# A change to a kernel

A Trainium2 kernel in raw Bass. Each change is traced through the code before it is run; then its result is given, and at the end why.

## The inputs

The reference program's inputs, by name, type and shape:

~~~text
x: float32 [4, 512, 512]
ctx_512: float32 [4, 512, 128]
mask_SxS2_bk1: bool [512, 512]
mask_BxS2_bf0: bool [4, 512]
L0_xattn_Wq: float32 [128, 128]
L0_xattn_bq: float32 [128]
L0_xattn_Wk: float32 [128, 128]
L0_xattn_bk: float32 [128]
L0_ffn_router_w: float32 [512, 8]
L0_ffn_gate_up_w: float32 [8, 512, 512]
L0_ffn_down_w: float32 [8, 256, 512]
L0_ffn_shared_gate_w: float32 [512, 256]
L0_ffn_shared_up_w: float32 [512, 256]
L0_ffn_shared_down_w: float32 [256, 512]
~~~

## The kernel

This version passes the check below. Parts that the changes do not touch are left out, as marked.

~~~python
import numpy as np
import concourse.bass as bass
from concourse import mybir
from contextlib import ExitStack
P = 128
B, S, D, H = 4, 512, 512, 128
T = B * S
TILES = T // P
RT = S // P
KC = D // P
E, K, I = 8, 2, 256
IC = I // P
SHARED = 0
CH = 2
ROUTED = (K * T + E * (P - 1)) // P
# ... lines 16 to 18 left out
BIG = 3e38
MASKED = -1e30
SCRATCH = 2048
XS = 4
X2S = 6
TS = 3
LAG = 2
AHEAD = 2
ROW = D + E
# ... lines 28 to 33 stand in the diff
    ALU, ACT, X = mybir.AluOpType, mybir.ActivationFunctionType, mybir.AxisListType.X
    x_t = x.rearrange("b (r p) d -> (b r) p d", p=P)
    out_t = out.rearrange("(t p) d -> t p d", p=P)
    xn_dram = nc.dram_tensor("xn_rows", (T, ROW), f32, kind="Internal").ap()
    xn_t = xn_dram.rearrange("(t p) d -> t p d", p=P)
    stack = ExitStack()
    with stack:
        def sem(name):
            return stack.enter_context(nc.semaphore(name))
        def sems(name, n=XS):
            return [sem(f"{name}{i}") for i in range(n)]
# ... lines 45 to 48 left out
        def new(name, shape, dt=f32):
            offset = top_of[0]
            top_of[0] = (offset + int(np.prod(shape[1:])) * size[dt] + 31) // 32 * 32
            assert top_of[0] <= nc.sbuf_usable_end
            return at(offset, name, shape, dt)
# ... lines 54 to 70 left out
        xn = at(gu_lo_at + 7 * 4096, "xn", [P, XS, D])
# ... lines 72 to 86 left out
        x2 = new("x2", [P, X2S, D])
        xin_at = here()
        xin = new("xin", [P, XS, D])
        new("xg_end", [P, XS * E])
        y = at(x2_at, "y", [P, XS, D])
        xg = at(xin_at, "xg", [P, XS, ROW])
        arena = [x2_at + XS * D * 4]
        def old(name, shape, dt=f32):
            offset = arena[0]
            arena[0] = (offset + int(np.prod(shape[1:])) * size[dt] + 31) // 32 * 32
            assert arena[0] <= xin_at + XS * D * 4
            return at(offset, name, shape, dt)
# ... lines 99 to 105 stand in the diff
        amap = at(both2_at, "amap", [P, 2, ROUTED])
        tok = at(both2_at + 320, "tok", [P, ROUTED])
        hole = at(both2_at + 480, "hole", [P, ROUTED])
        place = old("place", [P, TILES, E])
        other = at(arena[0], "other", [P, XS - 1, ROUTED])
        cmp = old("cmp", [P, E, TILES])
        ecmp = old("ecmp", [P, ROUTED, E], bf16)
        G = old("G", [P, NC, ROUTED], bf16)
        R = old("R", [P, NC, 2, ROUTED], bf16)
        OB = [at(x_hi_at + 2048, "OB0", [P, NC // 4, P], bf16), at(x_lo_at + 2048, "OB1", [P, NC // 4, P], bf16)]
        ident = new("ident", [P, P])
        ones = new("ones", [P, P], bf16)
        triangle = new("triangle", [P, P], bf16)
        iotap = new("iotap", [P, P], bf16)
# ... lines 120 to 126 stand in the diff
        jexpert = new("jexpert", [P, ROUTED], i32)
        jgather = new("jgather", [P, ROUTED], i32)
        jscatter = new("jscatter", [P, ROUTED], i32)
        jneed = new("jneed", [P, XS - 1, ROUTED], i32)
        efl = new("efl", [P, ROUTED])
        ohs = at(x_bf_at + 1024, "ohs", [P, (TILES + 2) * E], bf16)
        p8 = at(x_bf_at + 1024 + 288, "p8", [P, TILES, E])
        top = new("top", [P, K, TILES])
        best = new("best", [P, TILES])
        pexp = new("pexp", [P, TILES, E])
        slot = new("slot", [P, NC], i32)
        job = new("job", [P, NC], i32)
        row = new("row", [P, NC], i32)
# ... lines 140 to 144 left out
        rw = new("rw", [P, KC, E])
        rw_hi = new("rw_hi", [P, KC, E], f32r)
# ... lines 147 to 152 stand in the diff
        rstd = new("rstd", [P, XS, 2])
        nmr = new("nmr", [P, XS])
# ... lines 155 to 159 left out
        zeros = at(x2_at + (X2S - 1) * D * 4, "zeros", [P, D])
        qT = qkT[:, 0:T]
        kT = qkT[:, T:2 * T]
        bank = [stack.enter_context(nc.psum_tensor(f"bank{i}", [P, 512], f32)) for i in range(8)]
        ps_score = bank[0:2]
        ps_xT = bank[2:4]
        ps_hT = bank[5]
        ps_wT = bank[3]
        ps_ctxT = bank[4]
        ps_proj = bank[5:7]
        ps_logit = bank[7][:, 0:TILES * E]
# ... lines 171 to 179 stand in the diff
        ld_w, ld_b, ld_ctx0, ld_ctx, ld_mask, ld_rw = (
            sem("ld_w"), sem("ld_b"), sem("ld_ctx0"), sem("ld_ctx"), sem("ld_mask"), sem("ld_rw"))
        ld_x, ld_st, st_xn, st_y = sems("ld_x"), sems("ld_st", 3), sems("st_xn"), sems("st_y", X2S)
        gt_xg, add_y = sems("gt_xg"), sems("add_y")
        st_trash, st_p8 = sem("st_trash"), sem("st_p8")
        c_ident, c_half, c_table, zero_s = sem("c_ident"), sem("c_half"), sem("c_table"), sem("zero_s")
        hi_s, lo_s, rwhi_s, rwlo_s = sem("hi_s"), sem("lo_s"), sem("rwhi_s"), sem("rwlo_s")
        bq_ready, wT_ps, wT_ready, ctxT_ps, ctxT_ready, proj_ps, proj_ready = (
            sem("bq_ready"), sem("wT_ps"), sem("wT_ready"), sem("ctxT_ps"), sem("ctxT_ready"), sem("proj_ps"),
            sem("proj_ready"))
        pen_ready, pen_s = sem("pen_ready"), sem("pen_s")
        score_ps, raw_s, max_s, nbias_s, exp_s, rinv_s, x2_s = (
            sem("score_ps"), sem("raw_s"), sem("max_s"), sem("nbias_s"), sem("exp_s"), sem("rinv_s"), sem("x2_s"))
        bn1_s, bn2_s, mv1_s, mv2_s, ve_s, rstd_s, nmr_s, xn_s = (
            sem("bn1_s"), sem("bn2_s"), sem("mv1_s"), sem("mv2_s"), sem("ve_s"), sem("rstd_s"), sem("nmr_s"), sem("xn_s"))
        xT_ps, xhi_s, xbf_s, xlo_s, logit_ps = (
            sem("xT_ps"), sem("xhi_s"), sem("xbf_s"), sem("xlo_s"), sem("logit_ps"))
# ... lines 197 to 204 stand in the diff
        gu_src = gate_up_w.rearrange("e (k p) f -> e p k f", p=P)
        dn_src = down_w.rearrange("e (k p) d -> e p k d", p=P)
        def third(pair, c):
            place, i = c // 3, c % 3
            return pair[0][:, place, CH * i:CH * (i + 1), :] if i < 2 else pair[1][:, place]
        def chunks(s):
            return range(2 * s, 2 * s + 2) if s < 6 else range(s + 6, s + 7) if s < TILES - 1 else range(0)
        def stored_xn(t):
            return 16 * (t // XS + 1)
        def stored_y(t):
            return 16 * (t // X2S + 1)
        @block.sync
        def _(sp):
            ctx_rows = ctx.rearrange("b (r p) h -> p (b r) h", p=P)
            sp.dma_start(wqk[:, 0, :], wq).then_inc(ld_w, 16)
            sp.dma_start(wqk[:, 1, :], wk).then_inc(ld_w, 16)
            sp.dma_start(ctx_in[:, 0:RT], ctx_rows[:, 0:RT]).then_inc(ld_ctx0, 16)
            sp.dma_start(xin[:, 0, :], x_t[0]).then_inc(ld_x[0], 16)
            sp.dma_start(ctx_in[:, RT:], ctx_rows[:, RT:]).then_inc(ld_ctx, 16)
            for t in range(1, AHEAD):
                sp.dma_start(xin[:, t, :], x_t[t]).then_inc(ld_x[t], 16)
# ... lines 226 to 229 left out
            sp.dma_start(stage[:, 2], sd_w.rearrange("(k p) d -> p k d", p=P)).then_inc(ld_st[2], 16)
            for t in range(AHEAD, XS):
                sp.dma_start(xin[:, t, :], x_t[t]).then_inc(ld_x[t], 16)
            def weights(c):
                expert, i = c // 3 - 1, c % 3
                sp.wait_ge(lo_s, c - 2)
                src = gu_src[expert, :, CH * i:CH * (i + 1), :] if i < 2 else dn_src[expert]
                sp.dma_start(stage[:, i], src).then_inc(ld_st[i], 16)
            def x_load(t):
                sp.wait_ge(x2_s, t - XS + 1)
                sp.dma_start(xin[:, t % XS, :], x_t[t]).then_inc(ld_x[t % XS], 16)
            def xn_store(t):
                sp.wait_ge(xn_s, t + 1)
                sp.dma_start(xn_t[t][:, 0:D], xn[:, t % XS, :]).then_inc(st_xn[t % XS], 16)
            def y_store(t):
                sp.wait_ge(y_s, t + 1)
                sp.dma_start(out_t[t], x2[:, t % X2S, :]).then_inc(st_y[t % X2S], 16)
            for s in range(TILES):
                for c in chunks(s)[0:1]:
# ... lines 249 to 266 stand in the diff
            def then(ins):
                steps[0] += 1
                ins.then_inc(pool_step, 1)
                pool.wait_ge(pool_step, steps[0])
            g = nc.gpsimd
            def iota(dst, pattern, base_, mult):
                return g.iota(dst, pattern=pattern, base=base_, channel_multiplier=mult,
                              allow_small_or_imprecise_dtypes=True)
# ... lines 275 to 280 stand in the diff
                g.tensor_scalar(ve[:, r, first:end], mv[:, r, first:end, 1], EPS, None, ALU.add).then_inc(ve_s, 1)
                pool.wait_ge(ve_s, number)
                g.tensor_tensor(rstd[:, r, first:end], ve[:, r, first:end], mhalf[:, first:end], ALU.pow).then_inc(rstd_s, 1)
            def first_inv_std(t):
                pool.wait_ge(mv1_s, t + 1)
                inv_std((t - AHEAD) % XS, 1, 2, t + 1)
            def pair_inv_std(s):
                if s + AHEAD < TILES:
                    pool.wait_ge(mv1_s, s + AHEAD + 1)
# ... lines 290 to 297 stand in the diff
                g.tensor_tensor(pen[:, t % XS, :], mask_pen[:, t % RT, :], kpad_pen[:, t // RT, :],
                                ALU.add).then_inc(pen_s, 1)
            def low_part(c):
                pool.wait_ge(hi_s, c + 1)
                g.tensor_tensor(third((gu_lo, dn_lo), c), stage[:, c % 3], third((gu_hi, dn_hi), c).bitcast(f32),
                                ALU.subtract).then_inc(lo_s, 1)
# ... lines 304 to 307 left out
            first_inv_std(1)
            g.memset(zeros[:], 0.0).then_inc(zero_s, 1)
# ... lines 310 to 316 stand in the diff
                    low_part(c)
                pair_inv_std(s)
                for c in chunks(s)[1:]:
                    low_part(c)
                if s == 4:
                    iota(idx8[:], [[-1, E]], E, 0)
# ... lines 323 to 333 left out
                if s == 7:
                    g.memset(ones[:], 1.0)
# ... lines 336 to 352 stand in the diff
                    pool.wait_ge(table_s, 1)
                else:
                    pool.wait_ge(h_s, n - XS + 1)
                g.indirect_dma_start(
                    out=xg[:, r, :], out_offset=None, in_=xn_dram,
                    in_offset=bass.IndirectOffsetOnAxis(ap=jgather[:, n - TILES:n - TILES + 1], axis=0),
                    bounds_check=T - 1).then_inc(gt_xg[r], 16)
            def needed(n, d):
                return pool.value_load(jneed[0:1, d - 1, n - TILES:n - TILES + 1], min_val=16,
                                       max_val=16 * (ROUTED // XS + 1))
            def scatter(n):
                r, turn = n % XS, (n - TILES) // XS
                first = n < TILES + 2 * XS - 1
                need = [] if first else [needed(n, d) for d in range(1, XS)]
                pool.wait_ge(y_s, n + 1)
                for d in range(1, XS):
                    if not first:
                        pool.wait_ge(add_y[(n - d) % XS], need[d - 1])
                    elif n - d >= TILES:
                        pool.wait_ge(add_y[(n - d) % XS], 16 * ((n - d - TILES) // XS + 1))
                g.indirect_dma_start(
                    out=out, out_offset=bass.IndirectOffsetOnAxis(ap=jscatter[:, n - TILES:n - TILES + 1], axis=0),
                    in_=y[:, r, :], in_offset=None, bounds_check=T + XS * P - 1, compute_op=ALU.add).then_inc(add_y[r], 16)
            for t in range(TILES - XS, TILES):
                pool.wait_ge(st_xn[t % XS], stored_xn(t))
# ... lines 378 to 384 stand in the diff
            pool.wait_ge(st_trash, 16)
            pool.wait_ge(scatter_s, 1)
            pool.wait_ge(need_s, XS - 1)
            for n in range(TILES, JOBS):
# ... lines 389 to 394 stand in the diff
        def _(act):
            a = nc.scalar
# ... lines 397 to 412 left out
            def expo(s):
                act.wait_ge(nbias_s, s + 1)
                a.activation(ps_score[s % 2][:], ps_score[s % 2][:], ACT.Exp, bias=nbias[:, s % XS:s % XS + 1],
                             scale=rstd[:, (s - AHEAD) % XS, 1:2], accum_out=rowsum[:, s % XS:s % XS + 1]).then_inc(exp_s, 1)
            def high_part(c):
                act.wait_ge(ld_st[c % 3], 16 * (c // 3 + (2 if c % 3 < 2 else 1)))
                a.copy(third((gu_hi, dn_hi), c), stage[:, c % 3]).then_inc(hi_s, 1)
            def half_tanh(n):
                act.wait_ge(g_ps, n + 1)
                if n >= 2:
                    act.wait_ge(hT_ps, n - 1)
                a.activation(h[:, n % 2, :], ps_g(n)[:, 0:I], ACT.Tanh, scale=0.5).then_inc(act_s, 1)
# ... lines 425 to 431 left out
            def h_high(n):
                act.wait_ge(hT_ps, n + 1)
                if n >= 2:
                    act.wait_ge(y_ps, n - 1)
                bank_ = ps_hT[:, 0:I].rearrange("p (c t) -> p c t", c=IC)
                a.copy(h_hi[:, n % 2], bank_).then_inc(hhi_s, 1)
                a.copy(h_bf[:, n % 2], bank_).then_inc(hbf_s, 1)
            def chosen_exp(t):
                act.wait_ge(logit_ps, t + 1)
                a.activation(pexp[:, t, :], ps_logit[:, E * t:E * (t + 1)], ACT.Exp, scale=-1.0).then_inc(pexp_s, 1)
            def normal(s):
                act.wait_ge(nmr_s, s + 1)
                if s >= XS:
                    act.wait_ge(st_xn[s % XS], stored_xn(s - XS))
                    act.wait_ge(xT_ps, s - XS + 1)
                a.activation(xn[:, s % XS, :], x2[:, s % X2S, :], ACT.Identity, bias=nmr[:, s % XS:s % XS + 1],
                             scale=rstd[:, s % XS, 0:1]).then_inc(xn_s, 1)
# ... lines 449 to 453 left out
            act.wait_ge(bq_ready, 1)
            projections(0)
# ... lines 456 to 461 stand in the diff
                if s + 1 < B:
                    projections(s + 1)
                if s + 2 < B:
                    ctx_copy(s + 2)
                if j >= 0:
                    half_tanh(j)
                for c in chunks(s):
# ... lines 469 to 511 stand in the diff
            for n in range(TILES, JOBS):
                if n > TILES:
                    h_high(n - 1)
# ... lines 515 to 520 stand in the diff
            v = nc.vector
            def x_stats(t):
                r = (t - AHEAD) % XS
                dve.wait_ge(ld_x[t % XS], 16 * (t // XS + 1))
                v.bn_stats(bn[:, r, 1, :], xin[:, t % XS, :]).then_inc(bn1_s, 1)
            def x_mean(t):
                r = (t - AHEAD) % XS
                dve.wait_ge(bn1_s, t + 1)
                v.bn_aggr(mv[:, r, 1, :], bn[:, r, 1, :]).then_inc(mv1_s, 1)
            def x2_stats(t):
                dve.wait_ge(x2_s, t + 1)
                v.bn_stats(bn[:, t % XS, 0, :], x2[:, t % X2S, :]).then_inc(bn2_s, 1)
            def x2_mean(t):
                dve.wait_ge(bn2_s, t + 1)
                v.bn_aggr(mv[:, t % XS, 0, :], bn[:, t % XS, 0, :]).then_inc(mv2_s, 1)
            def raw_scores(t):
                dve.wait_ge(score_ps, t + 1)
                dve.wait_ge(mv1_s, t + 1)
                v.scalar_tensor_tensor(ps_score[t % 2][:], xin[:, t % XS, :], mv[:, (t - AHEAD) % XS, 1, 0:1],
                                       ps_score[t % 2][:], ALU.subtract, ALU.mult).then_inc(raw_s, 1)
            def mask_and_max(t):
                dve.wait_ge(raw_s, t + 1)
                dve.wait_ge(pen_s, t + 1)
                v.tensor_tensor_reduce(out=ps_score[t % 2][:], in0=ps_score[t % 2][:], in1=pen[:, t % XS, :], scale=1.0,
                                       scalar=MASKED / 2, op0=ALU.add, op1=ALU.max,
                                       accum_out=rowmax[:, t % XS:t % XS + 1]).then_inc(max_s, 1)
# ... lines 547 to 562 left out
            def x_low(n):
                dve.wait_ge(xbf_s, n + 1)
                if n >= TS:
                    dve.wait_ge(g_ps, n - TS + 1)
                    dve.wait_ge(logit_ps, min(n - TS + 1, TILES))
                v.tensor_tensor(x_lo[:, n % TS], rows_T(n), x_hi[:, n % TS].bitcast(f32), ALU.subtract).then_inc(xlo_s, 1)
            def h_low(n):
                dve.wait_ge(hbf_s, n + 1)
                if n >= 2:
                    dve.wait_ge(y_ps, n - 1)
                v.tensor_tensor(h_lo[:, n % 2], ps_hT[:, 0:I].rearrange("p (c t) -> p c t", c=IC),
                                h_hi[:, n % 2].bitcast(f32), ALU.subtract).then_inc(hlo_s, 1)
            def gated_shared(n):
                dve.wait_ge(act_s, n + 1)
                v.scalar_tensor_tensor(h[:, n % 2, :], h[:, n % 2, :], 1.0, ps_g(n)[:, 0:I], ALU.add,
                                       ALU.mult).then_inc(sm_s, 1)
                dve.wait_ge(sm_s, n + 1)
                v.scalar_tensor_tensor(h[:, n % 2, :], ps_g(n)[:, I:2 * I], 0.5, h[:, n % 2, :], ALU.mult,
                                       ALU.mult).then_inc(h_s, 1)
            def y_shared(n):
                dve.wait_ge(y_ps, n + 1)
                dve.wait_ge(xn_s, n + 1)
                v.tensor_tensor(x2[:, n % X2S, :], ps_y(n)[:], x2[:, n % X2S, :], ALU.add).then_inc(y_s, 1)
            dve.wait_ge(ld_mask, 32)
            v.tensor_scalar(mask_pen[:], mask_in[:], MASKED, None, ALU.mult).then_inc(pen_ready, 1)
            x_stats(0)
            x_mean(0)
            v.tensor_scalar(kpad_pen[:], kpad_in[:], MASKED, None, ALU.mult).then_inc(pen_ready, 1)
# ... lines 591 to 593 left out
            v.tensor_tensor(rw_lo[:], rw[:], rw_hi[:].bitcast(f32), ALU.subtract).then_inc(rwlo_s, 1)
            for s in range(TILES):
# ... lines 596 to 601 left out
                if j >= 1:
                    h_low(j - 1)
                if s + AHEAD < TILES:
                    x_mean(s + AHEAD)
# ... lines 606 to 609 left out
                    x2_mean(s)
                if j >= 0:
# ... lines 612 to 623 stand in the diff
                ins.then_inc(dve_step, 1)
# ... lines 625 to 657 stand in the diff
                then(v.tensor_reduce(ntile[0][:, 4:], cmp[:], X, ALU.add))
                for i, d in enumerate((1, 2, 4)):
                    then(v.tensor_tensor(ntile[i + 1][:, 4:], ntile[i][:, 4:], ntile[i][:, 4 - d:4 - d + E], ALU.add))
                then(v.tensor_tensor(base[:], ntile[3][:, 4:], ntile[0][:, 4:], ALU.subtract))
                then(v.scalar_tensor_tensor(place[:], base[:].unsqueeze(1).to_broadcast([P, TILES, E]), float(P),
                                            ps_rank[:, 0:TILES * E].rearrange("p (t e) -> p t e", e=E), ALU.mult, ALU.add))
            def place_of_choice():
                then(v.tensor_tensor(both2[:], oh[:], place[:].rearrange("p t e -> p (t e)").unsqueeze(1).to_broadcast(
                    [P, K, TILES * E]), ALU.mult))
# ... lines 667 to 671 left out
                v.tensor_copy(rowf[:], row[:]).then_inc(row_s, 1)
            def job_of_choice():
                v.tensor_tensor(G[:], wide(jobf[:], [P, NC, ROUTED]), jcolb[:].unsqueeze(1).to_broadcast([P, NC, ROUTED]),
                                ALU.is_equal).then_inc(G_s, 1)
                dve.wait_ge(G_s, 1)
                v.tensor_scalar(R[:, :, 0, :], G[:], tok1[:], None, ALU.mult).then_inc(R1_s, 1)
            def row_of_choice(part):
                n = NC // 4
                if part >= 2:
                    dve.wait_ge(map_ps, part - 1)
                dve.wait_ge(row_s, 1)
                v.tensor_tensor(OB[part % 2][:], iotap[:].unsqueeze(1).to_broadcast([P, n, P]),
                                wide(rowf[:, part * n:(part + 1) * n], [P, n, P]), ALU.is_equal).then_inc(OB_s, 1)
            def job_experts():
                then(v.tensor_tensor(ecmp[:], wide(jcol[:], [P, ROUTED, E]),
# ... lines 687 to 693 stand in the diff
                    v.scalar_tensor_tensor(jneed[:, d - 1, d:], other[:, d - 1, d:], 16.0, turns16[:, 0:ROUTED - d],
                                           ALU.mult, ALU.add).then_inc(need_s, 1)
            def tables():
                dve.wait_ge(map_s, 1)
                then(v.tensor_tensor(tok[:], amap[:, 0], amap[:, 1], ALU.add))
                v.tensor_scalar(jgather[:], tok[:], -1.0, 0.0, ALU.add, ALU.max).then_inc(table_s, 1)
# ... lines 700 to 712 stand in the diff
            row_of_choice(0)
            row_of_choice(1)
            row_of_choice(2)
# ... lines 716 to 729 stand in the diff
                dve.wait_ge(y_ps, n + 1)
                if n < TILES + XS:
                    dve.wait_ge(st_y[n % XS], 16 * ((TILES - 1 - n % XS) // X2S + 1))
                else:
                    dve.wait_ge(add_y[n % XS], 16 * ((n - TILES) // XS))
                v.tensor_copy(y[:, n % XS, :], ps_y(n)[:]).then_inc(y_s, 1)
            x_low(TILES)
            for n in range(TILES, JOBS):
                if n > TILES:
                    h_low(n - 1)
# ... lines 740 to 747 left out
        def _(pe):
            tn = nc.tensor
            def ctx_transpose(b):
# ... lines 751 to 753 left out
                for r in range(RT):
                    last = tn.transpose(ps_ctxT[:, r * P:(r + 1) * P], ctx_in[:, b * RT + r, :], ident[:])
# ... lines 756 to 764 left out
            def scores(t):
                pe.wait_ge(proj_ready, 2 * (t // RT + 1))
                if t >= 2:
                    pe.wait_ge(x2_s, t - 1)
                tn.matmul(ps_score[t % 2][:], qT[:, t * P:(t + 1) * P], kT[:, (t // RT) * S:(t // RT + 1) * S], start=True,
                          stop=True).then_inc(score_ps, 1)
            def xn_transpose(t):
                pe.wait_ge(xn_s, t + 1)
                if t:
                    pe.wait_ge(xbf_s, t)
                    pe.wait_ge(xlo_s, t)
                for k in range(KC):
                    last = tn.transpose(ps_xT[0][:, k * P:(k + 1) * P], xn[:, t % XS, k * P:(k + 1) * P], ident[:])
                last.then_inc(xT_ps, 1)
            def logits(t):
                if t == 0:
                    pe.wait_ge(rwlo_s, 1)
                else:
                    pe.wait_ge(pexp_s, t)
                pe.wait_ge(xlo_s, t + 1)
                pe.wait_ge(xbf_s, t + 1)
                dst = ps_logit[:, E * t:E * (t + 1)]
                for k in range(KC):
                    tn.matmul(dst, x_bf[:, t % TS, k, :], rw_lo[:, k, :], start=(k == 0), stop=False)
                for k in range(KC):
                    tn.matmul(dst, x_lo[:, t % TS, k, :], rw_hi[:, k, :], start=False, stop=False)
                for k in range(KC):
                    last = tn.matmul(dst, x_hi[:, t % TS, k, :], rw_hi[:, k, :], start=False, stop=(k == KC - 1))
# ... lines 793 to 799 stand in the diff
                for k in range(KC):
                    tn.matmul(ps_g(n)[:], x_hi[:, n % TS, k, :], gu_hi[:, e, k, :], start=(k == 0), stop=False)
            def gate_up_low(n, e):
# ... lines 803 to 808 stand in the diff
                last.then_inc(g_ps, 1)
            def h_transpose(n):
                pe.wait_ge(h_s, n + 1)
                if n:
                    pe.wait_ge(hlo_s, n)
                    pe.wait_ge(hbf_s, n)
                for c in range(IC):
                    last = tn.transpose(ps_hT[:, c * P:(c + 1) * P], h[:, n % 2, c * P:(c + 1) * P], ident[:])
# ... lines 817 to 823 stand in the diff
                for c in range(IC):
                    tn.matmul(ps_y(n)[:], h_hi[:, n % 2, c, :], dn_hi[:, e, c, :], start=(c == 0), stop=False)
                pe.wait_ge(hbf_s, n + 1)
                for c in range(IC):
                    tn.matmul(ps_y(n)[:], h_bf[:, n % 2, c, :], dn_lo[:, e, c, :], start=False, stop=False)
                pe.wait_ge(hlo_s, n + 1)
                for c in range(IC):
                    last = tn.matmul(ps_y(n)[:], h_lo[:, n % 2, c, :], dn_hi[:, e, c, :], start=False, stop=(c == IC - 1))
                last.then_inc(y_ps, 1)
            def ranks():
                pe.wait_ge(ohs_s, 1)
                pe.wait_ge(c_table, 1)
# ... lines 836 to 838 left out
                last = tn.matmul(ps_rank, triangle[:], ohs[:, E:], start=False, stop=True)
                last.then_inc(rank_ps, 1)
            def job_rows(part):
                n = NC // 4
                pe.wait_ge(OB_s, part + 1)
                for i in range(part * n, (part + 1) * n):
                    last = tn.matmul(ps_map, OB[part % 2][:, i - part * n, :], R[:, i].rearrange("p m j -> p (m j)"),
                                     start=(i == 0), stop=(i == NC - 1))
                last.then_inc(map_ps, 1)
            pe.wait_ge(c_ident, 1)
            pe.wait_ge(ld_w, 32)
            for w in range(2):
                last = tn.transpose(ps_wT[:, w * H:(w + 1) * H], wqk[:, w, :], ident[:])
            last.then_inc(wT_ps, 1)
# ... lines 853 to 856 left out
            for s in range(TILES):
                j = s - LAG
# ... lines 859 to 862 left out
                if j == 0:
                    pe.wait_ge(lo_s, 3)
# ... lines 865 to 895 stand in the diff
                pe.wait_ge(gt_xg[n % XS], 16 * ((n - TILES) // XS + 1))
                if n > TILES + 1:
                    pe.wait_ge(xbf_s, n - 1)
                    pe.wait_ge(xlo_s, n - 1)
                elif n == TILES:
                    pe.wait_ge(xbf_s, TILES)
                    pe.wait_ge(xlo_s, TILES)
                for k in range(KC):
                    last = tn.transpose(ps_xT[n % 2][:, k * P:(k + 1) * P], xg[:, n % XS, k * P:(k + 1) * P], ident[:])
                last.then_inc(xT_ps, 1)
            pe.wait_ge(expert_s, 1)
            x_transpose(TILES)
# ... lines 908 to 914 stand in the diff
                    pe.wait_ge(lo_s, CHUNKS)
                gate_up_high(n, e)
# ... lines 917 to 922 stand in the diff
                    down(n - 1, before)
                before = e
            h_transpose(JOBS - 1)
            down(JOBS - 1, before)
# ... lines 927 to 942 left out
~~~

## The check

Each version is built for the chip and then run in the instruction-level simulator with its race detector on. The run must end, and the outputs must be finite and agree with the reference within bounds. A version can fail by a data race, a semaphore race, a deadlock, NaN or inf, wrong values, a read of memory that it has not written, or a refusal by the build. The simulator fills memory that was never written with NaN and refuses most reads of bytes that still belong to an earlier tile. The race detector takes semaphore waits and drains, with what follows from them, as order. Queue order serves between TensorE's matmuls and transposes, except in the row-tile case below; on another engine it does not order a compute instruction's write after an earlier compute instruction's read, whatever the distance. It also counts as data races, when nothing orders them, two engines on one PSUM bank and 32-partition quadrant, reads included; two matmuls from different row tiles of one tiling mode into one bank and quadrant; and two Pool instructions in which different Q7 cores both read or both write the same 16 partitions, the cores being counted from each operand's start partition. A wait on an engine's compute instruction covers its earlier compute instructions. Most reads of SBUF or PSUM bytes last written under another tensor's name are refused, padding included.

## Change 1, to the kernel above

~~~diff
--- before.py
+++ after.py
@@ -28,6 +28,9 @@
 CHUNKS = 3 * (E + 1)
 EARLY = 3 * (E - 1)
 NC = K * TILES
+CAREFUL = 8
+READY = EARLY + 1
+FIRST = TILES - LAG
 def build(nc, x, ctx, mask, kpad, wq, bq, wk, bk, router_w, gate_up_w, down_w, sg_w, su_w, sd_w, out):
     f32r = mybir.dt.float32r
     f32, bf16, i32, u8 = mybir.dt.float32, mybir.dt.bfloat16, mybir.dt.int32, mybir.dt.uint8
@@ -99,7 +102,7 @@
         oh = old("oh", [P, K, TILES * E])
         eq_at = arena[0]
         eq = old("eq", [P, TILES, E])
-        lg2 = old("lg2", [P, TILES, E])
+        lgs = old("lgs", [P, TILES, E])
         both = at(eq_at, "both", [P, K, TILES * E])
         both2_at = arena[0]
         both2 = old("both2", [P, K, TILES * E])
@@ -120,7 +123,7 @@
         idx8 = new("idx8", [P, E])
         k128 = new("k128", [P, TILES])
         jcol = new("jcol", [P, ROUTED])
-        jlow = new("jlow", [P, XS], i32)
+        jlow = new("jlow", [P, CAREFUL], i32)
         tok1 = new("tok1", [P, 1])
         pidx = new("pidx", [P, ROUTED + 1])
         turns16 = new("turns16", [P, ROUTED + 1])
@@ -147,6 +150,7 @@
         rw_lo = new("rw_lo", [P, KC, E], bf16)
         bqk = new("bqk", [P, 2])
         mhalf = new("mhalf", [P, 2])
+        mone = new("mone", [P, 1])
         bn = new("bn", [P, XS, 2, 6])
         mv = new("mv", [P, XS, 2, 2])
         ve = new("ve", [P, XS, 2])
@@ -171,9 +175,9 @@
         ps_rank = bank[7][:, TILES * E:(2 * TILES + 1) * E]
         ps_map = bank[7][:, (2 * TILES + 1) * E:(2 * TILES + 1) * E + 2 * ROUTED]
         def ps_g(n):
-            return bank[0] if n >= TILES and n % 2 else bank[4]
+            return bank[0] if n >= TILES - 1 and n % 2 else bank[4]
         def ps_y(n):
-            return bank[1] if n >= TILES and n % 2 else bank[6]
+            return bank[1] if n >= TILES and n % 2 or n == TILES - 2 else bank[6]
         def rows_T(n):
             src = ps_xT[n % 2 if n >= TILES else 0]
             return src[:].rearrange("p (k t) -> p k t", k=KC)
@@ -197,8 +201,8 @@
         g_ps, act_s, sm_s, h_s, hT_ps, hhi_s, hbf_s, hlo_s, y_ps, y_s = (
             sem("g_ps"), sem("act_s"), sem("sm_s"), sem("h_s"), sem("hT_ps"), sem("hhi_s"), sem("hbf_s"), sem("hlo_s"),
             sem("y_ps"), sem("y_s"))
-        lg2_s, pexp_s, p8_s, ohs_s, rank_ps, G_s, R0_s, R1_s, OB_s, map_ps, map_s, expert_s, row_s, table_s, scatter_s, need_s = (
-            sem("lg2_s"), sem("pexp_s"), sem("p8_s"), sem("ohs_s"), sem("rank_ps"), sem("G_s"), sem("R0_s"), sem("R1_s"),
+        lgs_s, pexp_s, p8_s, ohs_s, rank_ps, G_s, R0_s, R1_s, OB_s, map_ps, map_s, expert_s, row_s, table_s, scatter_s, need_s = (
+            sem("lgs_s"), sem("pexp_s"), sem("p8_s"), sem("ohs_s"), sem("rank_ps"), sem("G_s"), sem("R0_s"), sem("R1_s"),
             sem("OB_s"), sem("map_ps"), sem("map_s"), sem("expert_s"), sem("row_s"), sem("table_s"), sem("scatter_s"), sem("need_s"))
         pool_step, dve_step = sem("pool_step"), sem("dve_step")
         block = stack.enter_context(nc.Block())
@@ -249,18 +253,18 @@
                     weights(c + 3)
                 if s + XS < TILES:
                     x_load(s + XS)
-                if s - LAG - 1 >= 0:
+                if 0 <= s - LAG - 1 < TILES - LAG - 2:
                     y_store(s - LAG - 1)
                 for c in chunks(s)[1:]:
                     weights(c + 3)
                 xn_store(s)
-            for c in range(EARLY + 3, CHUNKS):
+            weights(EARLY + 3)
+            sp.wait_ge(p8_s, 2)
+            sp.dma_start(xn_dram.rearrange("(t p) d -> p t d", p=P)[:, :, D:ROW], p8[:]).then_inc(st_p8, 16)
+            for t in range(FIRST - 2, TILES):
+                y_store(t)
+            for c in range(EARLY + 4, CHUNKS):
                 weights(c)
-            y_store(TILES - 3)
-            sp.wait_ge(p8_s, 1)
-            sp.dma_start(xn_dram.rearrange("(t p) d -> p t d", p=P)[:, :, D:ROW], p8[:]).then_inc(st_p8, 16)
-            y_store(TILES - 2)
-            y_store(TILES - 1)
         @block.gpsimd
         def _(pool):
             steps = [0]
@@ -275,6 +279,7 @@
             then(g.memset(ident[:], 0.0))
             g.affine_select(out=ident[:], in_=ident[:], compare_op=ALU.not_equal, fill=1.0, base=0,
                             pattern=[[-1, P]], channel_multiplier=1).then_inc(c_ident, 1)
+            g.memset(mone[:], -1.0)
             g.memset(mhalf[:], -0.5).then_inc(c_half, 1)
             pool.wait_ge(c_half, 1)
             def inv_std(r, first, end, number):
@@ -290,8 +295,9 @@
                 pool.wait_ge(mv2_s, s + 1)
                 inv_std(s % XS, 0, 2 if s + AHEAD < TILES else 1, s + AHEAD + 1)
                 pool.wait_ge(rstd_s, s + AHEAD + 1)
-                g.tensor_scalar(nmr[:, s % XS:s % XS + 1], mv[:, s % XS, 0, 0:1], rstd[:, s % XS, 0:1], -1.0,
-                                ALU.mult, ALU.mult).then_inc(nmr_s, 1)
+                if s < TILES - 1:
+                    g.tensor_scalar(nmr[:, s % XS:s % XS + 1], mv[:, s % XS, 0, 0:1], rstd[:, s % XS, 0:1], -1.0,
+                                    ALU.mult, ALU.mult).then_inc(nmr_s, 1)
             def penalty(t):
                 if t >= XS:
                     pool.wait_ge(max_s, t - XS + 1)
@@ -310,7 +316,18 @@
             pool.wait_ge(zero_s, 1)
             g.dma_start(out_t[TILES:TILES + XS].rearrange("r p d -> p r d"),
                         zeros[:].unsqueeze(1).to_broadcast([P, XS, D])).then_inc(st_trash, 16)
+            def late_low(c):
+                place, i = c // 3, c % 3
+                if i < 2:
+                    t = TILES - XS + 2 * (place - 7) + i
+                    pool.wait_ge(st_xn[t % XS], stored_xn(t))
+                    pool.wait_ge(xT_ps, t + 1)
+                else:
+                    pool.wait_ge(max_s, TILES)
+                low_part(c)
             for s in range(TILES):
+                if s == TILES - 1:
+                    late_low(EARLY)
                 if s + 2 < TILES:
                     penalty(s + 2)
                 for c in chunks(s)[0:1]:
@@ -336,17 +353,11 @@
                     then(g.memset(triangle[:], 1.0))
                     g.affine_select(out=triangle[:], in_=triangle[:], compare_op=ALU.is_gt, fill=0.0, base=0,
                                     pattern=[[1, P]], channel_multiplier=-1).then_inc(c_table, 1)
-            def late_low(c):
-                place, i = c // 3, c % 3
-                if i < 2:
-                    t = TILES - XS + 2 * (place - 7) + i
-                    pool.wait_ge(st_xn[t % XS], stored_xn(t))
-                    pool.wait_ge(xT_ps, t + 1)
-                else:
-                    pool.wait_ge(max_s, TILES)
-                low_part(c)
-            for c in range(EARLY, EARLY + 3):
-                late_low(c)
+            pool.wait_ge(pexp_s, TILES)
+            g.tensor_scalar(p8[:], pexp[:], BIG, 1.0, ALU.min, ALU.add).then_inc(p8_s, 1)
+            pool.wait_ge(p8_s, 1)
+            g.tensor_tensor(p8[:].rearrange("p t e -> p (t e)"), p8[:].rearrange("p t e -> p (t e)"),
+                            mone[:].to_broadcast([P, TILES * E]), ALU.pow).then_inc(p8_s, 1)
             def gather(n):
                 r = n % XS
                 if n < TILES + XS:
@@ -378,7 +389,7 @@
             pool.wait_ge(st_p8, 16)
             for n in range(TILES, TILES + XS):
                 gather(n)
-            for c in range(EARLY + 3, CHUNKS):
+            for c in range(READY, READY + 3):
                 late_low(c)
             for t in range(TILES - X2S, TILES):
                 pool.wait_ge(st_y[t % X2S], stored_y(t))
@@ -389,6 +400,8 @@
                 if n + XS < JOBS:
                     gather(n + XS)
                 scatter(n)
+                if n in (TILES + 1, TILES + 2):
+                    late_low(READY + 3 + n - TILES - 1)
             for n in range(JOBS - XS, JOBS):
                 pool.wait_ge(add_y[n % XS], 16 * ((n - TILES) // XS + 1))
         @block.scalar
@@ -456,6 +469,12 @@
             ctx_copy(1)
             act.wait_ge(ld_rw, 16)
             a.copy(rw_hi[:], rw[:]).then_inc(rwhi_s, 1)
+            def late_high(c):
+                if c % 3 < 2:
+                    act.wait_ge(score_ps, TILES)
+                else:
+                    act.wait_ge(pen_s, TILES)
+                high_part(c)
             for s in range(TILES):
                 j = s - LAG
                 expo(s)
@@ -469,43 +488,41 @@
                     high_part(c)
                 if s >= 1:
                     x_high(s - 1)
-                if j >= 0:
-                    h_high(j)
-                    chosen_exp(j)
-                normal(s)
-            def late_high(c):
-                if c % 3 < 2:
-                    act.wait_ge(score_ps, TILES)
-                else:
-                    act.wait_ge(pen_s, TILES)
-                high_part(c)
-            half_tanh(TILES - 2)
+                if s < TILES - 1:
+                    if j >= 0:
+                        h_high(j)
+                        chosen_exp(j)
+                    if s == TILES - 2:
+                        late_high(EARLY)
+                    normal(s)
+            chosen_exp(FIRST - 1)
+            h_high(FIRST - 1)
             x_high(TILES - 1)
-            h_high(TILES - 2)
             chosen_exp(TILES - 2)
-            late_high(EARLY)
-            act.wait_ge(lg2_s, 1)
-            chosen_exp(TILES - 1)
-            half_tanh(TILES - 1)
             late_high(EARLY + 1)
             late_high(EARLY + 2)
+            act.wait_ge(lgs_s, 2)
+            chosen_exp(TILES - 1)
+            half_tanh(TILES - 2)
+            half_tanh(TILES - 1)
             act.wait_ge(c_half, 1)
             a.activation(spent[:], mhalf[:, 0:1], ACT.Silu)
             act.wait_ge(G_s, 1)
             for t in range(TILES):
                 last = a.mul(R[:].rearrange("p (k t) m j -> p k t m j", k=K)[:, :, t, 1, :],
                              G[:].rearrange("p (k t) j -> p k t j", k=K)[:, :, t, :], float(P * t))
-            last.then_inc(R0_s, 1)
-            for c in range(EARLY + 3, CHUNKS):
-                late_high(c)
+                if t % (TILES // 2) == TILES // 2 - 1:
+                    last.then_inc(R0_s, 1)
+            late_high(EARLY + 3)
             act.wait_ge(map_ps, 4)
             a.copy(amap[:].rearrange("p a j -> p (a j)"), ps_map).then_inc(map_s, 1)
             def silu(n):
+                e = act.value_load(jexpert[0:1, n - TILES:n - TILES + 1], min_val=1, max_val=E)
                 act.wait_ge(g_ps, n + 1)
                 act.wait_ge(hT_ps, n - 1)
-                e = act.value_load(jexpert[0:1, n - TILES:n - TILES + 1], min_val=1, max_val=E)
                 a.activation(h[:, n % 2, :], ps_g(n)[:, 0:I], ACT.Silu,
                              scale=xg[:, n % XS, bass.ds(e + (D - 1), 1)]).then_inc(act_s, 1)
+            h_high(TILES - 2)
             h_high(TILES - 1)
             x_high(TILES)
             act.wait_ge(expert_s, 1)
@@ -515,6 +532,8 @@
                 silu(n)
                 if n + 1 < JOBS:
                     x_high(n + 1)
+                if n in (TILES + 1, TILES + 2):
+                    late_high(EARLY + 4 + n - TILES - 1)
             h_high(JOBS - 1)
         @block.vector
         def _(dve):
@@ -612,12 +631,11 @@
                     gated_shared(j)
                 if s < TILES - 1:
                     x2_stats(s)
-                if j >= 1:
-                    y_shared(j - 1)
-                if s < TILES - 1:
+                    if j >= 1:
+                        y_shared(j - 1)
                     x2_mean(s)
-                if s >= 1:
-                    x_low(s - 1)
+                    if s >= 1:
+                        x_low(s - 1)
             steps = [0]
             def then(ins):
                 steps[0] += 1
@@ -625,33 +643,40 @@
                 dve.wait_ge(dve_step, steps[0])
             def wide(column, shape):
                 return column.unsqueeze(2).to_broadcast(shape)
-            def choose():
-                dve.wait_ge(c_table, 1)
-                dve.wait_ge(logit_ps, TILES)
-                dve.wait_ge(pexp_s, TILES - 1)
-                for t in (TILES - X2S, TILES - X2S + 1):
-                    dve.wait_ge(st_y[t % X2S], stored_y(t))
+            def fetch(part, first, end):
+                dve.wait_ge(logit_ps, end)
+                if part == 0:
+                    dve.wait_ge(pexp_s, end)
+                    dve.wait_ge(st_y[(TILES - X2S) % X2S], stored_y(TILES - X2S))
+                else:
+                    dve.wait_ge(pexp_s, end - 1)
+                    dve.wait_ge(st_y[(TILES - X2S + 1) % X2S], stored_y(TILES - X2S + 1))
+                v.tensor_copy(lgs[:, first:end, :].rearrange("p t e -> p (t e)"), ps_logit[:, E * first:E * end]).then_inc(lgs_s, 1)
+                dve.wait_ge(lgs_s, part + 1)
+            def choose(k, first, end):
+                n = end - first
+                src = lgs[:, first:end, :]
+                ids = idx8[:].unsqueeze(1).to_broadcast([P, n, E])
+                chosen = oh[:, k].rearrange("p (t e) -> p t e", e=E)[:, first:end, :]
+                then(v.tensor_reduce(top[:, k, first:end], src, X, ALU.max))
+                then(v.tensor_tensor(eq[:, first:end, :], src, wide(top[:, k, first:end], [P, n, E]), ALU.is_equal))
+                then(v.tensor_tensor(eq[:, first:end, :], eq[:, first:end, :], ids, ALU.mult))
+                then(v.tensor_reduce(best[:, first:end], eq[:, first:end, :], X, ALU.max))
+                then(v.tensor_tensor(chosen, ids, wide(best[:, first:end], [P, n, E]), ALU.is_equal))
+                if k == 0:
+                    then(v.scalar_tensor_tensor(src, chosen, -BIG, src, ALU.mult, ALU.add))
+            def chosen_sum():
+                dve.wait_ge(g_ps, FIRST)
                 v.memset(ohs[:, 0:E], 0.0)
                 v.memset(ohs[:, (TILES + 1) * E:], 0.0)
-                lg = ps_logit.rearrange("p (t e) -> p t e", e=E)
-                ids = idx8[:].unsqueeze(1).to_broadcast([P, TILES, E])
-                src = lg
-                for k in range(K):
-                    chosen = oh[:, k].rearrange("p (t e) -> p t e", e=E)
-                    then(v.tensor_reduce(top[:, k], src, X, ALU.max))
-                    then(v.tensor_tensor(eq[:], src, wide(top[:, k], [P, TILES, E]), ALU.is_equal))
-                    then(v.tensor_tensor(eq[:], eq[:], ids, ALU.mult))
-                    then(v.tensor_reduce(best[:], eq[:], X, ALU.max))
-                    then(v.tensor_tensor(chosen, ids, wide(best[:], [P, TILES, E]), ALU.is_equal))
-                    if k == 0:
-                        v.scalar_tensor_tensor(lg2[:], chosen, -BIG, lg, ALU.mult, ALU.add).then_inc(lg2_s, 1)
-                        dve.wait_ge(lg2_s, 1)
-                        src = lg2[:]
                 v.tensor_tensor(ohs[:, E:(TILES + 1) * E], oh[:, 0], oh[:, 1], ALU.add).then_inc(ohs_s, 1)
-            def weights_of_choices():
-                dve.wait_ge(pexp_s, TILES)
-                then(v.tensor_scalar(p8[:], pexp[:], BIG, 1.0, ALU.min, ALU.add))
-                v.reciprocal(p8[:], p8[:]).then_inc(p8_s, 1)
+            def last_normal():
+                t = TILES - 1
+                dve.wait_ge(rstd_s, t + AHEAD + 1)
+                dve.wait_ge(st_xn[t % XS], stored_xn(t - XS))
+                dve.wait_ge(xT_ps, t - XS + 1)
+                v.tensor_scalar(xn[:, t % XS, :], x2[:, t % X2S, :], mv[:, t % XS, 0, 0:1], rstd[:, t % XS, 0:1],
+                                ALU.subtract, ALU.mult).then_inc(xn_s, 1)
             def count():
                 dve.wait_ge(rank_ps, 1)
                 then(v.tensor_tensor(cmp[:], wide(ps_rank[:, TILES * E:], [P, E, TILES]), k128[:].unsqueeze(1).to_broadcast([P, E, TILES]), ALU.is_gt))
@@ -687,7 +712,7 @@
                                      ntile[3][:, 4:].unsqueeze(1).to_broadcast([P, ROUTED, E]), ALU.is_ge))
                 then(v.tensor_reduce(efl[:], ecmp[:], X, ALU.add))
                 then(v.tensor_scalar(jexpert[:], efl[:], float(E - 1), 1.0, ALU.min, ALU.add))
-                v.tensor_scalar(jlow[:], jexpert[:, 0:XS], 3.0, 3.0, ALU.mult, ALU.add).then_inc(expert_s, 1)
+                v.tensor_scalar(jlow[:], jexpert[:, 0:CAREFUL], 3.0, 3.0, ALU.mult, ALU.add).then_inc(expert_s, 1)
             def scatter_waits():
                 for d in range(1, XS):
                     then(v.tensor_tensor(other[:, d - 1, d:], efl[:, d:], efl[:, 0:ROUTED - d], ALU.not_equal))
@@ -700,13 +725,18 @@
                 then(v.tensor_scalar(hole[:], tok[:], 0.0, None, ALU.is_equal))
                 then(v.tensor_tensor(hole[:], hole[:], pidx[:, 0:ROUTED], ALU.mult))
                 v.scalar_tensor_tensor(jscatter[:], tok[:], -1.0, hole[:], ALU.add, ALU.add).then_inc(scatter_s, 1)
-            gated_shared(TILES - 2)
-            h_low(TILES - 3)
+            fetch(0, 0, FIRST)
+            x_low(TILES - 2)
+            last_normal()
+            choose(0, 0, FIRST)
             x_low(TILES - 1)
-            y_shared(TILES - 3)
-            choose()
-            h_low(TILES - 2)
-            weights_of_choices()
+            choose(1, 0, FIRST)
+            fetch(1, FIRST, TILES)
+            choose(0, FIRST, TILES)
+            choose(1, FIRST, TILES)
+            chosen_sum()
+            h_low(FIRST - 1)
+            y_shared(FIRST - 2)
             count()
             place_of_choice()
             job_of_choice()
@@ -716,14 +746,17 @@
             row_of_choice(3)
             job_experts()
             tables()
+            gated_shared(TILES - 2)
+            y_shared(FIRST - 1)
             gated_shared(TILES - 1)
+            h_low(TILES - 2)
             scatter_waits()
+            h_low(TILES - 1)
             y_shared(TILES - 2)
-            h_low(TILES - 1)
             y_shared(TILES - 1)
             def gated(n):
+                e = dve.value_load(jexpert[0:1, n - TILES:n - TILES + 1], min_val=1, max_val=E)
                 dve.wait_ge(act_s, n + 1)
-                e = dve.value_load(jexpert[0:1, n - TILES:n - TILES + 1], min_val=1, max_val=E)
                 v.scalar_tensor_tensor(h[:, n % 2, :], ps_g(n)[:, I:2 * I], xg[:, n % XS, bass.ds(e + (D - 1), 1)],
                                        h[:, n % 2, :], ALU.mult, ALU.mult).then_inc(h_s, 1)
             def y_routed(n):
@@ -793,7 +826,9 @@
                 last.then_inc(logit_ps, 1)
             def gate_up_high(n, e):
                 pe.wait_ge(xhi_s, n + 1)
-                if n > TILES + 1:
+                if n == TILES - 1:
+                    pe.wait_ge(x2_s, n)
+                elif n > TILES + 1:
                     pe.wait_ge(h_s, n - 1)
                 elif n:
                     pe.wait_ge(h_s, min(n, TILES))
@@ -803,6 +838,7 @@
                 pe.wait_ge(xbf_s, n + 1)
                 for k in range(KC):
                     tn.matmul(ps_g(n)[:], x_bf[:, n % TS, k, :], gu_lo[:, e, k, :], start=False, stop=False)
+            def gate_up_rest(n, e):
                 pe.wait_ge(xlo_s, n + 1)
                 for k in range(KC):
                     last = tn.matmul(ps_g(n)[:], x_lo[:, n % TS, k, :], gu_hi[:, e, k, :], start=False, stop=(k == KC - 1))
@@ -817,7 +853,11 @@
                 last.then_inc(hT_ps, 1)
             def down(n, e):
                 pe.wait_ge(hhi_s, n + 1)
-                if n > TILES + 1:
+                if n == TILES - 2:
+                    pe.wait_ge(x2_s, TILES)
+                elif n == TILES - 1:
+                    pe.wait_ge(y_s, n - 1)
+                elif n > TILES + 1:
                     pe.wait_ge(y_s, n - 1)
                 elif n:
                     pe.wait_ge(y_s, min(n, TILES))
@@ -865,31 +905,37 @@
                 if j >= 0:
                     gate_up_high(j, SHARED)
                     gate_up_low(j, SHARED)
+                    gate_up_rest(j, SHARED)
                 if j >= 1:
                     down(j - 1, SHARED)
                 if s >= 1:
                     xn_transpose(s - 1)
                 if s + 1 < TILES:
                     scores(s + 1)
-                if j >= 0:
+                if 0 <= j < FIRST - 1:
                     h_transpose(j)
                     logits(j)
+            logits(FIRST - 1)
+            h_transpose(FIRST - 1)
             gate_up_high(TILES - 2, SHARED)
+            xn_transpose(TILES - 1)
+            pe.wait_ge(lgs_s, 1)
+            logits(TILES - 2)
             gate_up_low(TILES - 2, SHARED)
-            xn_transpose(TILES - 1)
-            logits(TILES - 2)
-            down(TILES - 3, SHARED)
-            h_transpose(TILES - 2)
             logits(TILES - 1)
+            gate_up_rest(TILES - 2, SHARED)
             gate_up_high(TILES - 1, SHARED)
             gate_up_low(TILES - 1, SHARED)
             pe.wait_ge(pexp_s, TILES)
             ranks()
-            down(TILES - 2, SHARED)
-            pe.wait_ge(R0_s, 1)
+            gate_up_rest(TILES - 1, SHARED)
+            down(FIRST - 1, SHARED)
             pe.wait_ge(R1_s, 1)
             for part in range(4):
+                pe.wait_ge(R0_s, min(part + 1, 2))
                 job_rows(part)
+            h_transpose(TILES - 2)
+            down(TILES - 2, SHARED)
             h_transpose(TILES - 1)
             down(TILES - 1, SHARED)
             def x_transpose(n):
@@ -908,7 +954,7 @@
             before = None
             for n in range(TILES, JOBS):
                 e = pe.value_load(jexpert[0:1, n - TILES:n - TILES + 1], min_val=0, max_val=E)
-                if n < TILES + XS:
+                if n < TILES + CAREFUL:
                     low = pe.value_load(jlow[0:1, n - TILES:n - TILES + 1], min_val=6, max_val=CHUNKS)
                     pe.wait_ge(lo_s, low)
                 else:
@@ -917,6 +963,7 @@
                 if n > TILES:
                     h_transpose(n - 1)
                 gate_up_low(n, e)
+                gate_up_rest(n, e)
                 if n + 1 < JOBS:
                     x_transpose(n + 1)
                 if n > TILES:
~~~

### Trace

1. The diff, in order.
- Constants CAREFUL=8, READY=22 and FIRST=14. `lgs` replaces `lg2`, `jlow` has 8 columns, and `mone` is new.
- `ps_g(15)` becomes bank 0, `ps_y(14)` bank 1. `lgs_s` replaces `lg2_s`.
- SP: y_store 12..15 leave the loop; `weights(24)`, the p8 store, y_store 12..15, then weights 25 and 26.
- Pool: `mone` memset, no nmr for tile 15, `late_low(21)` at s=15, p8 by min/add then `pow`, late_low 22..24 after the first gathers, 25 and 26 after scatters 17 and 18.
- ACT: `late_high(21)` at s=14, no `normal(15)`, reordered tail, `R0_s` raised twice, late_high 25 and 26 in the job loop.
- DVE: `fetch`, split `choose`, `chosen_sum`, `last_normal`, reordered tail.
- PE: split gate_up, new bank waits, `lgs_s` wait, R0_s per part, new tail order, `jlow` for 8 jobs.

2. Arena bytes from x2 slot 4: oh 0..1024, eq ..1536, lgs ..2048, both2 from 2048 (slot 5). Does `fetch(0)` write before tile 10 left slot 4? It waits `st_y[4]` for stored_y(10)=32. Slot 5 held tile 11; `fetch(1)` waits `st_y[5]`=32 before both2 is used. y_store(11) runs at s=14 and needs y_s 12, from y_shared(11) at DVE s=14. Both are covered.

3. The removed `dve.wait_ge(c_table, 1)` had guarded `idx8`. Is its iota now unordered? It is issued on Pool at s=4. `last_normal` waits `rstd_s` 18, raised by Pool at s=15, before the first choose. A wait covers earlier compute instructions of that engine, so idx8 is ordered, and so are the s=7 tables. PE keeps its own c_table wait in `ranks`.

4. Bank 7. fetch(0) waits logit_ps 14 and pexp_s 14. PE's next write, logits(14), waits `lgs_s` 1 and pexp_s 14. chosen_exp(14) follows logit_ps 15. fetch(1) waits logit_ps 16 and pexp_s 15; chosen_exp(15) waits lgs_s 2; ranks waits pexp_s 16. job_rows waits R1_s, raised after DVE's rank reads. PE, ACT and DVE therefore alternate, as the Trainium skill's PSUM page requires per bank and quadrant.

5. Banks 0 and 1. scores(14) used bank 0, and `gate_up_high(15)` waits x2_s 15. scores(15) used bank 1, and down(14) waits x2_s 16. down(15) uses bank 6 and waits y_s 14, which is y_shared(13), the previous reader. Jobs 16 and 17 wait h_s 16 and y_s 16. gate_up_high(14) on bank 4 waits h_s 14. No two engines meet there.

6. `xn_s` has increments 1..15 from ACT and 16 from DVE. Can DVE's fill a wait for 15? Before it, x_low(14) waits xbf_s 15, hence x_high(14), xT_ps 15, and xn_transpose(14), which waited xn_s 15. So DVE's increment always follows all fifteen; no wait can be met by a different one. Its write to xn slot 3 waits st_xn[3]=48 (tile 11 stored) and xT_ps 12. It reads mv and rstd after rstd_s 18, and `(x-mean)*rstd` equals the old scale and bias form.

7. Order at the turn. PE s=15: gate_up 13, down 12, transpose 14. Then logits(13) needs pexp_s 13 (ACT s=14) and xlo_s 14 (DVE s=14). ACT chosen_exp(13) makes pexp_s 14; fetch(0), x_low(14) and last_normal follow. PE h_transpose(13) has h_s 14, hlo_s 13 and hbf_s 13. xn_transpose(15) gets xn_s 16 and xlo_s 15. ACT x_high(15), chosen_exp(14); DVE x_low(15); PE logits(15); DVE fetch(1); ACT chosen_exp(15). No backward dependence appears.

8. Second half. chosen_sum raises ohs_s, and ranks runs. h_low(13) and y_shared(12) precede count, so down(13) has hlo_s 14 and y_s 13. job_rows: OB parts alternate and R0_s 1 covers t 0..7 of both k, enough for part 0 (i 0..7); part 1 needs t 8..15 and waits 2. ACT map copy, DVE tables, gated_shared(14), PE h_transpose(14) with h_s 15, ACT h_high(14), DVE h_low(14), PE down(14), h_transpose(15), then h_high(15), h_low(15), down(15). half_tanh(15) needs g_ps 16 and hT_ps 14, both issued earlier on PE. No cycle.

9. Late chunks. Chunk 21 overlays xn slot 0: late_low(21) waits st_xn[0]=64 and xT_ps 13, and low_part waits hi_s 22. ACT's late_high(21) at s=14 waits score_ps 16; scores(15) is issued at PE s=14 and needs x2_s 14 and, earlier, xn_transpose(13) with xn_s 14, so it does not need normal(14). weights(24) waits lo_s 22. weights(25) waits lo_s 23, which Pool reaches after gathers that need st_p8, already issued by SP; the y_stores before it need y_s 16, from shared work only.

10. Can PE block on lo_s with `jlow` for 8 jobs? Before any scatter lo_s reaches 25, enough for expert 7 (24). Expert 8 needs 27. One expert takes at most 2048 choices, so the others hold at least 16 jobs; expert 8 starts at offset 16 or later. Job offset 8 waits 27. Chunk 26 follows scatter(18), which needs y of job 18 and the scatters of jobs 16 and 17. ACT's late_high 25 and 26 sit after silu 17 and 18 with stage loads free to arrive. It drains.

11. p8 and ohs lie in x_bf slot 1, tile 13 before and tile 16 after. Pool writes p8 after pexp_s 16, which follows logits(15) and so every tile 13 matmul that reads x_bf. OB0 and OB1, over x_hi and x_lo slot 1, are guarded by the same logit_ps 14. `mone` is covered by the c_half wait. The in-place pow waits p8_s 1 and SP waits 2. pow of 1+min(exp, 3e38) to -1 is finite and equals the reciprocal. All operands are SBUF, legal for Pool.

12. choose halves: k=0 masks lgs in place through `then`, k=1 reads it; columns 14 and 15 are fetched afterwards. The moved `value_load` calls follow expert_s on ACT and the completed `then` on DVE. SBUF growth is one 32-byte entry; jlow stays within its 32-byte rounding.

13. No fault was found. The riskiest new access is the DVE write and increment in `last_normal`, closed by x_low(14)'s `dve.wait_ge(xbf_s, n + 1)` and the st_xn and xT_ps waits. Left-out lines (x_high's waits, the s=15 stats) stay a small doubt. The forecast is a pass.

Verdict before the run: it passes the check (chance of passing: 85 in 100).

### Result

The version passed the check. It also gave the right result on a Trainium2 chip.

## Why change 1 passed

A near version failed with a data race:

~~~text
RaceCondition: Single-core race (core 0)
WRITE(cmp_87) without proper synchronization with prior op READ(x2_72) that updates st_y5 to 32, but this WRITE only waited on st_y5 >= 16. The prior op is SDMA packets on HWDGE queue of SP (qSPDynamicHW) engines 0,1,2,3,4,5,6,7,8,9,10,11,12,13,14,15 (#71 on engine 0).
Prior Instruction I-275 :  SP DMACopy wait:S[y_s]>=12 out=[dt.float32@out_rows_set+720896:[[512, 128], [1, 512]]] in=[dt.float32@x2_72_set+2560:[[3072, 128], [1, 512]]] queue=qSPDynamicHW mode=Copy oob_is_err=True cce_op=AluOpType.bypass single_packet=False ant_dge_precooked=True  update:S[st_y5]+=16
[cut]
~~~

From that version to this one:

~~~diff
--- before.py
+++ after.py
@@ -651,4 +651,5 @@
                 else:
                     dve.wait_ge(pexp_s, end - 1)
+                    dve.wait_ge(st_y[(TILES - X2S + 1) % X2S], stored_y(TILES - X2S + 1))
                 v.tensor_copy(lgs[:, first:end, :].rearrange("p t e -> p (t e)"), ps_logit[:, E * first:E * end]).then_inc(lgs_s, 1)
                 dve.wait_ge(lgs_s, part + 1)
~~~

The fragile place is the scratch arena laid over `x2`. Counted from slot 4, `oh` takes bytes 0 to 1024, `eq` runs to 1536 and `lgs` to 2048. `both2` runs to 3072, `place` to 3584 and `cmp` to 4096. The last three fill slot 5, which SP's `y_store(11)` still has to read.

The old `choose()` waited on both slots in one loop. The change splits that loop. `fetch(0)` waits on `st_y[4]` for 32 before `lgs` is written. `fetch(1)` holds `dve.wait_ge(st_y[(TILES - X2S + 1) % X2S], stored_y(TILES - X2S + 1))`, which is `st_y[5]` at 32.

The near version lacks exactly that line. Its message names I-275, reading `x2_72_set+2560`, which is slot 5, into `out_rows_set+720896`, which is tile 11. It sets that read against a write of `cmp`, the first slot 5 scratch written, in `count()`. DVE had only waited for 16, the store of tile 5.

The rule is in the check and the message: a DMA's read must be ordered, by semaphore waits or drains and what follows from them, before a compute instruction rewrites the bytes. The Trainium skill's DMA page likewise says that only the full increment shows completion. Whether the near version would give wrong values on a chip is not run.

The trace in hindsight. The forecast was right. Step 2 decided it: it laid out the arena in bytes and closed slot 5 with "fetch(1) waits `st_y[5]`=32", the very line whose removal the near run punishes. It named `both2`; the message adds that `cmp` is the earlier writer there. One detail of step 1 is false: only y_store 12 leaves SP's loop, because 13 to 15 already stood after it in the old code; nothing in the forecast rests on it. The result settles for the simulator the doubt in step 13 over left-out lines, such as the waits of `x_high`. The chip run adds a right result on hardware, but does not by itself show every order to be enforced.

To carry over. When a block that guarded several reused slots is split, list for each slot the first new writer under any name, and check that a wait for the full completion count of the last DMA reading that slot still stands before it.
